# A change to a kernel

A Trainium2 kernel in raw Bass. Each change is traced through the code before it is run; then its result is given, and at the end why.

## The inputs

From the reference program:

~~~python
kernel_name = 'mk_dlrm_tower_d1_rec_r8_4e8bcf'
~~~

The reference program's inputs, by name, type and shape:

~~~text
r_gnn_feature: float32 [512, 128]
ids: int32 [512, 33]
tbl_0: float32 [1250, 128]
tbl_1: float32 [12500, 128]
tbl_2: float32 [1000, 128]
tbl_3: float32 [12500, 128]
tbl_4: float32 [1000, 128]
tbl_5: float32 [12500, 128]
tbl_6: float32 [1000, 128]
tbl_7: float32 [12500, 128]
tbl_8: float32 [125000, 128]
tbl_9: float32 [12500, 128]
tbl_10: float32 [1250, 128]
tbl_11: float32 [1000, 128]
tbl_12: float32 [1000, 128]
tbl_13: float32 [12500, 128]
tbl_14: float32 [1250, 128]
tbl_15: float32 [12500, 128]
tbl_16: float32 [1000, 128]
tbl_17: float32 [1250, 128]
tbl_18: float32 [12500, 128]
tbl_19: float32 [1250, 128]
tbl_20: float32 [1000, 128]
tbl_21: float32 [1000, 128]
tbl_22: float32 [1000, 128]
tbl_23: float32 [1000, 128]
tbl_24: float32 [1250, 128]
tbl_25: float32 [1250, 128]
tbl_26: float32 [1250, 128]
tbl_27: float32 [1250, 128]
tbl_28: float32 [1000, 128]
tbl_29: float32 [1250, 128]
tbl_30: float32 [1000, 128]
tbl_31: float32 [1250, 128]
tbl_32: float32 [1000, 128]
W_top1: float32 [384, 512]
b_top1: float32 [512]
W_top2: float32 [512, 256]
b_top2: float32 [256]
W_top3: float32 [256, 1]
L0_rec_attn_W: float32 [128, 128]
L0_rec_attn_b: float32 [128]
~~~

## The kernel

This version passes the check below. Lines that stand in the diff are not repeated here, as marked.

~~~python
from contextlib import ExitStack
import numpy as np
import concourse.bass as bass
from concourse import mybir
BATCH = 512
FIELDS = 33
DIM = 128
TILE = 128
TILES = BATCH // TILE
SHIFTS = FIELDS // 2
PAIRS = SHIFTS * FIELDS
WIDE = FIELDS + SHIFTS
QUAD = 4
QUADS = TILE // QUAD
BODIES = QUADS // 2
DIRECT = 6
SPLIT = SHIFTS - DIRECT
DCOLS = DIRECT * FIELDS
SCOLS = SPLIT * FIELDS
HALF = PAIRS // 2
BANK = 512
# ... lines 22 to 27 stand in the diff
XFIELDS = 4
PRO = 10
SIDE = 2 * GROUPS + 2
HID1 = 512
HID2 = 256
def field_attention_tower(nc, gnn, ids, tables, w1, b1, w2, b2, w3, attn_w, attn_b, out):
    f32 = mybir.dt.float32
    f32r = mybir.dt.float32r
    ALU = mybir.AluOpType
    ACT = mybir.ActivationFunctionType
    AX = mybir.AxisListType.X
    AP = bass.AP
    rows_dram = nc.dram_tensor("rows_scratch", (TILES, TILE, FIELDS * DIM), f32)
    square_dram = nc.dram_tensor("square_scratch", (TILES, TILE, SQUARE), f32)
    with ExitStack() as ctx:
        def sb(name, shape, dt=f32):
            return ctx.enter_context(nc.sbuf_tensor(name, shape, dt))
        def sem(name):
            return ctx.enter_context(nc.semaphore(name))
        ids_sb = sb("ids_sb", [128, TILES, FIELDS], mybir.dt.int32)
        rows = sb("rows", [128, FIELDS, DIM])
        stage = sb("stage", [128, XFIELDS * DIM])
        emb = [sb(f"emb{i}", [128, TILE * WIDE]) for i in range(3)]
        prod_d = sb("prod_d", [128, 2, QUAD * DCOLS])
        prod_s = sb("prod_s", [128, 2, QUAD * SCOLS])
        high = sb("high", [128, 2, QUAD * SCOLS], f32r)
        low = sb("low", [128, 2, QUAD * SCOLS], f32r)
        fm = sb("fm", [128, 2, QUAD * PAIRS])
        gnn_sb = sb("gnn_sb", [128, TILES, DIM])
        gT = sb("gT", [128, BATCH])
        diag = [sb(f"diag{i}", [128, QUADS * QUAD * 32]) for i in range(2)]
        pick = sb("pick", [128, 2, QUAD * 32])
        wn = sb("wn", [128, DIM])
        wT = sb("wT", [128, 128])
        w_hi = sb("w_hi", [128, 128], f32r)
        w_lo = sb("w_lo", [128, 128], f32r)
        ident = sb("ident", [128, 128])
        attn_b_sb = sb("attn_b_sb", [128, 1])
        scores = sb("scores", [128, PAIRS])
        expd = sb("expd", [128, PAIRS])
        neg_max = sb("neg_max", [128, 1])
        total = sb("total", [128, 1])
        inv_total = sb("inv_total", [128, 1])
        square = sb("square", [128, WIDE * FIELDS])
        folded = expd
        yrows = sb("yrows", [2 * FIELDS, YPAIRS, DIM])
        ymat = sb("ymat", [2 * FIELDS, YPAIRS, YCOLS])
        ytmp = sb("ytmp", [128, 2, YPAIRS * FIELDS])
        z_raw = sb("z_raw", [128, BATCH])
# ... lines 77 to 83 stand in the diff
        h2 = fm[:, :, :].rearrange("p a n -> p (a n)")[:, 4 * BATCH:6 * BATCH]
        y_sb = ytmp[0:1, :, :].rearrange("p h n -> p (h n)")[:, 0:BATCH]
        ps = ctx.enter_context(nc.psum_tensor("ps", [128, 4, BANK], f32))
        ps_sc = ctx.enter_context(nc.psum_tensor("ps_sc", [128, 2, BANK], f32))
        ps_y = ctx.enter_context(nc.psum_tensor("ps_y", [128, 2, BANK], f32))
        s_ids = sem("s_ids")
        s_wload = sem("s_wload")
        s_mlpload = sem("s_mlpload")
        s_ident = sem("s_ident")
        s_zero = sem("s_zero")
        s_field = [sem(f"s_field{i}") for i in range(9)]
        s_gather = sem("s_gather")
        s_rows_out = sem("s_rows_out")
        s_stage = sem("s_stage")
        s_emb = sem("s_emb")
        s_diag = sem("s_diag")
        s_pick = [sem("s_pick0"), sem("s_pick1")]
        s_split_w = sem("s_split_w")
        s_prod_d = sem("s_prod_d")
        s_prod_s = sem("s_prod_s")
        s_high = sem("s_high")
        s_low = sem("s_low")
        s_main = sem("s_main")
        s_relu = sem("s_relu")
        s_xpose = sem("s_xpose")
        s_copied = sem("s_copied")
        s_scores = sem("s_scores")
        s_sc_out = sem("s_sc_out")
        s_max = sem("s_max")
        s_exp = sem("s_exp")
        s_inv = sem("s_inv")
# ... lines 115 to 124 stand in the diff
        def segments():
            for t in range(TILES):
                for k, n in ((0, 1), (1, 1), (2, 1), (3, 1), (4, 1), (FIRST_SIDE, 1), (FIRST_SIDE + 1, 1), (FIRST_SIDE + 2, GROUPS - 2),
                             (LAST_SIDE, 1), (LAST_SIDE + 1, 1), (LAST_SIDE + 2, 1)):
                    yield t, k, n
        def run(eng, body):
            for t, k, n in segments():
                if n == 1:
                    body(t, k, k)
                else:
                    with eng.Fori(0, n) as i:
                        body(t, k + i, k)
        def wait(eng, s, v):
            if not isinstance(v, int) or v > 0:
                eng.wait_ge(s, v)
        def side_x(t, k0):
# ... lines 141 to 146 stand in the diff
            sp.dma_start(ids_sb[:, :, :], ids.rearrange("(t p) f -> p t f", p=128)).then_inc(s_ids, 16)
            sp.dma_start(wn[:, :], attn_w).then_inc(s_wload, 16)
            sp.dma_start(gnn_sb[:, :, :], gnn.rearrange("(t p) a -> p t a", p=128)).then_inc(s_wload, 16)
            sp.dma_start(attn_b_sb[:, :], attn_b.rearrange("(a o) -> a o", o=1)).then_inc(s_wload, 16)
            with nc.allow_non_contiguous_dma(reason="a few hundred words of biases and output weights"):
                sp.dma_start(w3_sb[:, :], w3.rearrange("(c p) o -> p (c o)", p=128)).then_inc(s_mlpload, 16)
                sp.dma_start(b1_sb[:, :], b1.rearrange("(c p) -> p c", p=128)).then_inc(s_mlpload, 16)
                sp.dma_start(b2_sb[:, :], b2.rearrange("(c p) -> p c", p=128)).then_inc(s_mlpload, 16)
            def pick_load(t, k, q):
                sp.wait_ge(s_diag, t + 1)
                wait(sp, s_scores, 2 * (BODIES * t + k) + q - 1)
                sp.dma_start(pick[:, q, :], diag[t % 2][:, bass.ds((2 * k + q) * 128, 128)]).then_inc(s_pick[q], 16)
            def side_loads(t, g):
                wait(sp, s_y, 2 * (GROUPS * t + g))
                for r in range(2):
                    lane = slice(FIELDS * r, FIELDS * (r + 1))
                    src = AP(tensor=rows_dram, offset=t * TILE * FIELDS * DIM + (16 * g + r) * FIELDS * DIM,
                             ap=[[DIM, FIELDS], [2 * FIELDS * DIM, YPAIRS], [1, DIM]])
                    sp.dma_start(yrows[lane, :, :], src).then_inc(s_ylo, 16)
                    src = AP(tensor=square_dram, offset=t * TILE * SQUARE + (16 * g + r) * SQUARE,
                             ap=[[FIELDS, FIELDS], [2 * SQUARE, YPAIRS], [1, FIELDS]])
                    sp.dma_start(ymat[lane, :, lane], src).then_inc(s_ylo, 16)
            def body(t, k, k0):
                pick_load(t, k, 0)
                pick_load(t, k, 1)
                if FIRST_SIDE - 1 <= k0 < LAST_SIDE and t < TILES - 1:
                    if k0 == FIRST_SIDE - 1:
                        sp.wait_ge(s_gather, 16 * FIELDS * (t + 1))
                    sp.wait_ge(s_xpose, PRO + SIDE * t + 2 * (k - FIRST_SIDE + 1))
                    if k0 == LAST_SIDE - 1:
                        sp.dma_start(stage[:, 0:DIM], rows[:, FIELDS - 1, :]).then_inc(s_stage, 16)
                    else:
                        sp.dma_start(stage[:, :], rows[:, bass.ds(XFIELDS * (k - FIRST_SIDE + 1), XFIELDS), :]
                                     .rearrange("p f d -> p (f d)")).then_inc(s_stage, 16)
                if FIRST_SIDE - 1 <= k0 < LAST_SIDE - 1 and t > 0:
                    if k0 == FIRST_SIDE - 1:
                        sp.wait_ge(s_rows_out, 16 * t)
                        sp.wait_ge(s_square_out, 32 * t)
                    side_loads(t - 1, k - FIRST_SIDE + 1)
            for t in range(TILES):
# ... lines 187 to 192 stand in the diff
                    sp.dma_start(w2_sb, w2.rearrange("(c p) n -> p c n", p=128)).then_inc(s_mlpload, 16)
                with sp.Fori(FIRST_SIDE, LAST_SIDE - 1) as k:
# ... lines 195 to 205 stand in the diff
        def _(pool):
            pool.memset(ident[:, :], 0.0).then_inc(s_ident, 1)
            pool.wait_ge(s_ident, 1)
            pool.affine_select(out=ident[:, :], in_=ident[:, :], compare_op=ALU.not_equal, fill=1.0,
                               base=0, pattern=[[-1, 128]], channel_multiplier=1).then_inc(s_ident, 1)
            def gather(t, f):
# ... lines 212 to 222 stand in the diff
            for i, s in enumerate(s_field):
                pool.wait_ge(s, 16 * min(XFIELDS, FIELDS - XFIELDS * i))
            pool.dma_start(rows_dram[0], rows[:, :, :].rearrange("p f d -> p (f d)")).then_inc(s_rows_out, 16)
            for t in range(1, TILES):
                pool.wait_ge(s_rows_out, 16 * t)
                if t == 1:
                    pool.wait_ge(s_xpose, PRO)
                else:
                    pool.wait_ge(s_stage, 16 * (GROUPS + 1) * (t - 1))
                for f in range(FIELDS):
                    gather(t, f).then_inc(s_gather, 16)
# ... lines 234 to 242 stand in the diff
            nc.vector.memset(diag[1][:, :], 0.0).then_inc(s_zero, 1)
            nc.vector.memset(square[:, :], 0.0).then_inc(s_zero, 1)
            nc.vector.memset(ymat[:, :, :], 0.0).then_inc(s_zero, 1)
            dve.wait_ge(s_split_w, 2)
            nc.vector.tensor_tensor(w_lo[:, :], wT[:, :], w_hi[:, :], ALU.subtract).then_inc(s_split_w, 1)
            def products(dst, t, k, q, first, count):
                e, row = emb[t % 3], TILE * WIDE
                at = (2 * k + q) * WIDE
                a = AP(tensor=e, offset=at, ap=[[row, 128], [32 * WIDE, QUAD], [0, count], [1, FIELDS]])
                b = AP(tensor=e, offset=at + first, ap=[[row, 128], [32 * WIDE, QUAD], [1, count], [1, FIELDS]])
                o = dst.rearrange("p (g s i) -> p g s i", g=QUAD, i=FIELDS)
                return nc.vector.tensor_tensor(o, a, b, ALU.mult)
            def low_half(n, q):
                wait(dve, s_prod_s, n + 1)
                wait(dve, s_high, n + 1)
                wait(dve, s_main, 3 * (n - 1))
                nc.vector.tensor_tensor(low[:, q, :], prod_s[:, q, :], high[:, q, :],
                                        ALU.subtract).then_inc(s_low, 1)
            def y_half(t, g, h):
                at = 2 * (GROUPS * t + g) + h
                dve.wait_ge(s_y, at + 1)
                wait(dve, s_z, at - 1)
                e = AP(tensor=emb[t % 3], offset=(16 * g + 8 * h) * WIDE,
                       ap=[[TILE * WIDE, 128], [WIDE, 8], [1, FIELDS]])
                nc.vector.tensor_tensor(ytmp[:, h, :].rearrange("p (b i) -> p b i", i=FIELDS), e,
                                        ps_y[:, h, 0:8 * FIELDS].rearrange("p (b i) -> p b i", i=FIELDS),
                                        ALU.mult).then_inc(s_ymul, 1)
                dve.wait_ge(s_ymul, at + 1)
                nc.vector.tensor_reduce(z_raw[:, bass.ds(TILE * t + 16 * g + 8 * h, 8)],
                                        ytmp[:, h, :].rearrange("p (b i) -> p b i", i=FIELDS),
                                        axis=AX, op=ALU.add).then_inc(s_z, 1)
            def softmax_max(t):
                dve.wait_ge(s_sc_out, t + 1)
                nc.vector.tensor_reduce(neg_max[:, :], scores[:, :], axis=AX, op=ALU.max,
                                        negate=True).then_inc(s_max, 1)
            def softmax_scale(t):
                dve.wait_ge(s_exp, t + 1)
                nc.vector.reciprocal(inv_total[:, :], total[:, :]).then_inc(s_inv, 1)
                dve.wait_ge(s_inv, t + 1)
                wait(dve, s_square_out, 32 * t)
                band = AP(tensor=square, offset=FIELDS,
                          ap=[[WIDE * FIELDS, 128], [FIELDS, SHIFTS], [FIELDS + 1, FIELDS]])
                nc.vector.tensor_scalar(band, expd[:, :].rearrange("p (s i) -> p s i", i=FIELDS),
                                        inv_total[:, 0:1], None, ALU.mult).then_inc(s_band, 1)
                dve.wait_ge(s_band, t + 1)
                nc.vector.tensor_tensor(folded[:, :], square[:, 0:SHIFTS * FIELDS],
                                        square[:, SQUARE:SQUARE + SHIFTS * FIELDS], ALU.add).then_inc(s_square, 1)
# ... lines 290 to 307 stand in the diff
            run(dve, body)
# ... lines 309 to 323 stand in the diff
            def make_diag(t, copied):
                act.wait_ge(s_copied, copied)
                if t >= 2:
                    for q in range(2):
                        act.wait_ge(s_pick[q], 16 * BODIES * (t - 1))
                dst = AP(tensor=diag[t % 2], offset=0, ap=[[QUADS * 128, 128], [129, QUADS], [32, QUAD]])
                src = AP(tensor=gT, offset=TILE * t, ap=[[BATCH, 128], [1, QUADS], [32, QUAD]])
                nc.scalar.activation(dst, src, ACT.Copy).then_inc(s_diag, 1)
            act.wait_ge(s_xpose, 1)
            nc.scalar.activation(wT[:, :], ps[:, 0, 0:128], ACT.Copy).then_inc(s_split_w, 1)
            nc.scalar.activation(gT[:, 0:TILE], ps[:, 0, 128:256], ACT.Copy).then_inc(s_copied, 1)
            act.wait_ge(s_split_w, 1)
            nc.scalar.activation(w_hi[:, :], wT[:, :], ACT.Copy).then_inc(s_split_w, 1)
            act.wait_ge(s_zero, 4)
            make_diag(0, 1)
# ... lines 339 to 346 stand in the diff
                if j == 0:
                    wait(act, s_scores, n - 1)
                if j == 0:
                    dst = AP(tensor=fm, offset=q * QUAD * PAIRS,
                             ap=[[2 * QUAD * PAIRS, 128], [2 * PAIRS, 2], [PAIRS, 2], [1, DCOLS]])
                    src = ps[:, 2 * slot:2 * slot + 2, 0:2 * DCOLS].rearrange("p c (g n) -> p c g n", g=2)
                else:
                    dst = AP(tensor=fm, offset=q * QUAD * PAIRS + 2 * (j - 1) * PAIRS + DCOLS,
                             ap=[[2 * QUAD * PAIRS, 128], [PAIRS, 2], [1, SCOLS]])
                    src = ps[:, 2 * slot:2 * slot + 2, 0:SCOLS]
                nc.scalar.activation(dst, src, ACT.Relu, bias=attn_b_sb[:, 0:1]).then_inc(s_relu, 1)
            def high_half(n, q):
                act.wait_ge(s_prod_s, n + 1)
                wait(act, s_main, 3 * (n - 1))
                wait(act, s_low, n - 1)
                nc.scalar.activation(high[:, q, :], prod_s[:, q, :], ACT.Copy).then_inc(s_high, 1)
            def scores_out(t):
                act.wait_ge(s_scores, QUADS * (t + 1))
                wait(act, s_exp, t)
                nc.scalar.activation(scores[:, :].rearrange("p (c n) -> p c n", c=2), ps_sc[:, :, 0:HALF],
                                     ACT.Copy).then_inc(s_sc_out, 1)
            def exponentials(t):
                act.wait_ge(s_max, t + 1)
# ... lines 370 to 400 stand in the diff
                if n == 1:
                    body(t, k, k, t if k else t - 1, (k - 1) % BODIES, (k - 1) % BODIES)
# ... lines 403 to 425 stand in the diff
            pe.wait_ge(s_wload, 48)
            nc.tensor.transpose(ps[:, 0, 0:128], wn[:, :], ident[:, :])
            nc.tensor.transpose(ps[:, 0, 128:256], gnn_sb[:, 0, :], ident[:, :]).then_inc(s_xpose, 1)
            for v in range(1, PRO):
                f, n = XFIELDS * (v - 1), min(XFIELDS, FIELDS - XFIELDS * (v - 1))
                pe.wait_ge(s_field[v - 1], 16 * n)
                if v >= 2:
                    pe.wait_ge(s_copied, v - 1)
                for c in range(n):
                    last = nc.tensor.transpose(ps[:, 2 * (v % 2), c * TILE:(c + 1) * TILE],
# ... lines 436 to 463 stand in the diff
                                                    prod_d[:, q, c * 2 * DCOLS:(c + 1) * 2 * DCOLS],
                                                    start=True, stop=True)
                    else:
                        for a, (w, p) in enumerate(((w_hi, high), (w_hi, low), (w_lo, high))):
                            for c in range(2):
                                g = 2 * (j - 1) + c
                                last = nc.tensor.matmul(ps[:, 2 * slot + c, 0:SCOLS], w[:, :],
                                                        p[:, q, g * SCOLS:(g + 1) * SCOLS],
# ... lines 472 to 488 stand in the diff
                for c in range(2):
                    for g in range(QUAD):
                        last = nc.tensor.matmul(ps_sc[32 * g:32 * g + 32, c, 0:HALF],
                                                pick[:, q, 32 * g:32 * g + 32],
                                                fm[:, q, g * PAIRS + c * HALF:g * PAIRS + (c + 1) * HALF],
                                                start=first, stop=last_quad)
                last.then_inc(s_scores, 1)
            def y_multiply(t, g, h):
                at = 2 * (GROUPS * t + g) + h
                if h == 0:
                    pe.wait_ge(s_ylo, 64 * (GROUPS * t + g + 1))
                wait(pe, s_ymul, at - 1)
                for m in range(YPAIRS // 2):
                    last = nc.tensor.matmul(ps_y[:, h, m * YCOLS:(m + 1) * YCOLS], yrows[:, YPAIRS // 2 * h + m, :],
                                            ymat[:, YPAIRS // 2 * h + m, :], start=True, stop=True)
                last.then_inc(s_y, 1)
# ... lines 505 to 547 stand in the diff
    from concourse import mybir as _mybir
    from concourse.bass_utils import run_bass_kernel_spmd as _run
    nc = _bacc.Bacc("TRN2", target_bir_lowering=False, num_devices=1)
    arrays, aps = {}, {}
    for name, value in inputs.items():
        a = _np.ascontiguousarray(value)
        arrays[f"in_{name}_dram"] = a
        aps[name] = nc.dram_tensor(f"in_{name}_dram", a.shape, _mybir.dt.from_np(a.dtype), kind="ExternalInput").ap()
    out = nc.dram_tensor("out_0_dram", (BATCH, 1), _mybir.dt.float32, kind="ExternalOutput").ap()
    field_attention_tower(nc, aps["r_gnn_feature"], aps["ids"], [aps[f"tbl_{f}"] for f in range(FIELDS)],
                          aps["W_top1"], aps["b_top1"], aps["W_top2"], aps["b_top2"], aps["W_top3"],
                          aps["L0_rec_attn_W"], aps["L0_rec_attn_b"], out)
    r = _run(nc, [arrays], core_ids=[0])
    return r.results[0]["out_0_dram"]
~~~

## The check

Each version is built for the chip and then run in the instruction-level simulator with its race detector on. The run must end, and the outputs must be finite and agree with the reference within bounds. A version can fail by a data race, a semaphore race, a deadlock, NaN or inf, wrong values, a read of memory that it has not written, or a refusal by the build. The simulator fills memory that was never written with NaN and refuses most reads of bytes that still belong to an earlier tile.

## Change 1, to the kernel above

~~~diff
--- before.py
+++ after.py
@@ -22,6 +22,8 @@
 GROUPS = 8
 YPAIRS = 8
 YCOLS = 2 * FIELDS
+TPAIRS = TILE // 4
+EARLY = BATCH - TILE
 SQUARE = FIELDS * FIELDS
 FIRST_SIDE = 5
 LAST_SIDE = FIRST_SIDE + GROUPS
@@ -77,7 +79,10 @@
         w3_sb = sb("w3_sb", [128, 2])
         b1_sb = sb("b1_sb", [128, 4])
         b2_sb = sb("b2_sb", [128, 2])
-        zT = scores[:, 0:BATCH]
+        tail_rows = [v[0:2 * FIELDS, 0:TPAIRS * DIM].rearrange("p (m d) -> p m d", d=DIM)
+                     for v in (rows[:, :, :].rearrange("p f d -> p (f d)"), emb[1])]
+        tail_mat = emb[2][0:2 * FIELDS, 0:2 * TPAIRS * YCOLS].rearrange("p (m i) -> p m i", i=YCOLS)
+        zT = emb[1][:, TPAIRS * DIM:TPAIRS * DIM + BATCH]
         w1_sb = diag[0][:, 0:3 * HID1].rearrange("p (c n) -> p c n", c=3)
         w2_sb = diag[0][:, 3 * HID1:3 * HID1 + 4 * HID2].rearrange("p (c n) -> p c n", c=4)
         h1 = fm[:, :, :].rearrange("p a n -> p (a n)")[:, 0:4 * BATCH]
@@ -115,10 +120,17 @@
         s_band = sem("s_band")
         s_square = sem("s_square")
         s_square_out = sem("s_square_out")
+        s_square_last = sem("s_square_last")
         s_ylo = sem("s_ylo")
         s_y = sem("s_y")
         s_ymul = sem("s_ymul")
         s_z = sem("s_z")
+        s_tail_rows = sem("s_tail_rows")
+        s_tail_zero = sem("s_tail_zero")
+        s_tail_mat = sem("s_tail_mat")
+        s_tail_y = sem("s_tail_y")
+        s_tail_ymul = sem("s_tail_ymul")
+        s_tail_z = sem("s_tail_z")
         s_mlp = sem("s_mlp")
         s_mlpact = sem("s_mlpact")
         s_out = sem("s_out")
@@ -141,6 +153,10 @@
             return t < TILES - 1 and FIRST_SIDE <= k0 <= LAST_SIDE
         def side_y(t, k0):
             return t > 0 and FIRST_SIDE <= k0 < LAST_SIDE
+        def store_square(eng, t, stored):
+            dst = square_dram[t]
+            eng.dma_start(dst[:, 0:SHIFTS * FIELDS], folded[:, :]).then_inc(stored, 16)
+            eng.dma_start(dst[:, SHIFTS * FIELDS:SQUARE], square[:, SHIFTS * FIELDS:SQUARE]).then_inc(stored, 16)
         block = ctx.enter_context(nc.Block())
         @block.sync
         def _(sp):
@@ -187,6 +203,14 @@
                 for k in range(FIRST_SIDE):
                     body(t, k, k)
                 if t == TILES - 1:
+                    sp.wait_ge(s_rows_out, 16 * TILES)
+                    sp.wait_ge(s_stage, 16 * (GROUPS + 1) * (TILES - 1))
+                    sp.wait_ge(s_z, 2 * GROUPS * (TILES - 2))
+                    for h in range(2):
+                        for r in range(2):
+                            src = AP(tensor=rows_dram, offset=(t * TILE + 2 * TPAIRS * h + r) * FIELDS * DIM,
+                                     ap=[[DIM, FIELDS], [2 * FIELDS * DIM, TPAIRS], [1, DIM]])
+                            sp.dma_start(tail_rows[h][FIELDS * r:FIELDS * (r + 1), :, :], src).then_inc(s_tail_rows, 16)
                     for q in range(2):
                         sp.wait_ge(s_pick[q], 16 * BODIES * t)
                     sp.dma_start(w1_sb, w1.rearrange("(c p) n -> p c n", p=128)).then_inc(s_mlpload, 16)
@@ -195,11 +219,17 @@
                     body(t, k, FIRST_SIDE)
                 for k in range(LAST_SIDE - 1, BODIES):
                     body(t, k, k)
-            sp.wait_ge(s_rows_out, 16 * TILES)
-            sp.wait_ge(s_square_out, 32 * TILES)
-            with sp.Fori(0, GROUPS) as g:
-                side_loads(TILES - 1, g)
-            sp.wait_ge(s_mlpact, 8)
+            t = TILES - 1
+            sp.wait_ge(s_square, TILES)
+            store_square(sp, t, s_square_last)
+            sp.wait_ge(s_square_last, 32)
+            sp.wait_ge(s_tail_zero, 1)
+            for r in range(2):
+                lane = slice(FIELDS * r, FIELDS * (r + 1))
+                src = AP(tensor=square_dram, offset=(t * TILE + r) * SQUARE,
+                         ap=[[FIELDS, FIELDS], [2 * SQUARE, 2 * TPAIRS], [1, FIELDS]])
+                sp.dma_start(tail_mat[lane, :, lane], src).then_inc(s_tail_mat, 16)
+            sp.wait_ge(s_mlpact, 16)
             sp.dma_start(out.rearrange("b o -> o b"), y_sb).then_inc(s_out, 16)
             sp.wait_ge(s_out, 16)
         @block.gpsimd
@@ -212,11 +242,6 @@
                 return pool.indirect_dma_start(
                     out=rows[:, f, :], out_offset=None, in_=tables[f],
                     in_offset=bass.IndirectOffsetOnAxis(ap=ids_sb[:, t, f:f + 1], axis=0))
-            def store_square(t):
-                pool.wait_ge(s_square, t + 1)
-                dst = square_dram[t].rearrange("b (j i) -> b (j i)", i=FIELDS)
-                pool.dma_start(dst[:, 0:SHIFTS * FIELDS], folded[:, :]).then_inc(s_square_out, 16)
-                pool.dma_start(dst[:, SHIFTS * FIELDS:], square[:, SHIFTS * FIELDS:SQUARE]).then_inc(s_square_out, 16)
             pool.wait_ge(s_ids, 16)
             for f in range(FIELDS):
                 gather(0, f).then_inc(s_field[f // XFIELDS], 16)
@@ -234,9 +259,12 @@
                 pool.wait_ge(s_gather, 16 * FIELDS * t)
                 pool.dma_start(rows_dram[t], rows[:, :, :].rearrange("p f d -> p (f d)")).then_inc(s_rows_out, 16)
                 if t >= 2:
-                    store_square(t - 2)
-            store_square(TILES - 2)
-            store_square(TILES - 1)
+                    pool.wait_ge(s_square, t - 1)
+                    store_square(pool, t - 2, s_square_out)
+            pool.wait_ge(s_square, TILES - 1)
+            store_square(pool, TILES - 2, s_square_out)
+            pool.wait_ge(s_z, 2 * GROUPS * (TILES - 1))
+            pool.memset(tail_mat, 0.0).then_inc(s_tail_zero, 1)
         @block.vector
         def _(dve):
             nc.vector.memset(diag[0][:, :], 0.0).then_inc(s_zero, 1)
@@ -290,18 +318,22 @@
             def body(t, k, k0):
                 if k0 == 0:
                     dve.wait_ge(s_emb, t + 1)
+                    if t == 0:
+                        dve.wait_ge(s_copied, PRO)
                 if t > 0 and k0 == 2:
                     softmax_max(t - 1)
                 if t > 0 and k0 == 3:
                     softmax_scale(t - 1)
                 for q in range(2):
                     n = 2 * (BODIES * t + k) + q
+                    if t == 0 and k0 == 0 and q == 0:
+                        products(prod_d[:, q, :], t, k, q, 1, DIRECT).then_inc(s_prod_d, 1)
                     wait(dve, s_low, n - 1)
                     products(prod_s[:, q, :], t, k, q, DIRECT + 1, SPLIT).then_inc(s_prod_s, 1)
                     if t > 0 or k0 > 0 or q > 0:
                         low_half(n - 1, 1 - q)
-                    wait(dve, s_main, 3 * (n - 2) + 1)
-                    products(prod_d[:, q, :], t, k, q, 1, DIRECT).then_inc(s_prod_d, 1)
+                        wait(dve, s_main, 3 * (n - 2) + 1)
+                        products(prod_d[:, q, :], t, k, q, 1, DIRECT).then_inc(s_prod_d, 1)
                     if t > 0 and FIRST_SIDE < k0 <= LAST_SIDE:
                         y_half(t - 1, k - FIRST_SIDE - 1, q)
             dve.wait_ge(s_zero, 4)
@@ -309,15 +341,26 @@
             low_half(2 * BODIES * TILES - 1, 1)
             softmax_max(TILES - 1)
             softmax_scale(TILES - 1)
-            with dve.Fori(0, GROUPS) as g:
-                y_half(TILES - 1, g, 0)
-                y_half(TILES - 1, g, 1)
+            for g in range(GROUPS):
+                bank = (ps_y, ps_sc)[g % 2]
+                dve.wait_ge(s_tail_y, g + 1)
+                wait(dve, s_z, 2 * GROUPS * (TILES - 1))
+                e = AP(tensor=emb[(TILES - 1) % 3], offset=16 * g * WIDE,
+                       ap=[[TILE * WIDE, 128], [8 * WIDE, 2], [WIDE, 8], [1, FIELDS]])
+                wait(dve, s_tail_z, g)
+                nc.vector.tensor_tensor(ytmp[:, :, :].rearrange("p h (b i) -> p h b i", i=FIELDS), e,
+                                        bank[:, :, 0:8 * FIELDS].rearrange("p h (b i) -> p h b i", i=FIELDS),
+                                        ALU.mult).then_inc(s_tail_ymul, 1)
+                dve.wait_ge(s_tail_ymul, g + 1)
+                nc.vector.tensor_reduce(z_raw[:, EARLY + 16 * g:EARLY + 16 * (g + 1)],
+                                        ytmp[:, :, :].rearrange("p h (b i) -> p (h b) i", i=FIELDS),
+                                        axis=AX, op=ALU.add).then_inc(s_tail_z, 1)
         @block.scalar
         def _(act):
             def emb_copy(e, f, n, src):
                 dst = AP(tensor=e, offset=f, ap=[[TILE * WIDE, 128], [1, n], [WIDE, TILE]])
-                return nc.scalar.activation(dst, src.rearrange("p (f b) -> p f b", b=TILE), ACT.Copy)
-            def emb_finish(t, copied):
+                return nc.scalar.activation(dst, src, ACT.Copy)
+            def emb_repeat(t, copied):
                 act.wait_ge(s_copied, copied)
                 v = emb[t % 3][:, :].rearrange("p (b f) -> p b f", f=WIDE)
                 nc.scalar.activation(v[:, :, FIELDS:WIDE], v[:, :, 0:SHIFTS], ACT.Copy).then_inc(s_emb, 1)
@@ -339,8 +382,10 @@
             for v in range(1, PRO):
                 f, n = XFIELDS * (v - 1), min(XFIELDS, FIELDS - XFIELDS * (v - 1))
                 act.wait_ge(s_xpose, v + 1)
-                emb_copy(emb[0], f, n, ps[:, 2 * (v % 2), 0:n * TILE]).then_inc(s_copied, 1)
-            emb_finish(0, PRO)
+                emb_copy(emb[0], f, n, ps[:, 2 * (v % 2), 0:n * TILE].rearrange("p (f b) -> p f b", b=TILE))\
+                    .then_inc(s_copied, 1)
+                if f + n == SHIFTS:
+                    emb_repeat(0, v + 1)
             act.wait_ge(s_wload, 48)
             def relu(n, q, j, slot):
                 act.wait_ge(s_main, 3 * n + j + 1)
@@ -370,31 +415,37 @@
                 wait(act, s_square_out, 32 * t)
                 nc.scalar.activation(expd[:, :], scores[:, :], ACT.Exp, bias=neg_max[:, 0:1],
                                      accum_out=total[:, 0:1]).then_inc(s_exp, 1)
-            def drain_quad(t, k, k0, q):
+            def drain_start(t, k, q):
                 n = 2 * (BODIES * t + k) + q
-                x = side_x(t, k0)
-                for j in range(3):
-                    relu(n, q, j, j % 2 if x else (3 * q + j) % 2)
-                if x:
+                relu(n, q, 0, (3 * q) % 2)
+                relu(n, q, 1, (3 * q + 1) % 2)
+            def drain_end(t, k, k0, q):
+                n = 2 * (BODIES * t + k) + q
+                slot = q % 2
+                relu(n, q, 2, slot)
+                if side_x(t, k0):
                     v = PRO + SIDE * t + 2 * (k - FIRST_SIDE) + q
                     act.wait_ge(s_xpose, v + 1)
                     if k0 < LAST_SIDE:
                         emb_copy(emb[(t + 1) % 3], XFIELDS * (k - FIRST_SIDE) + 2 * q, 2,
-                                 ps[:, 2, 0:2 * TILE]).then_inc(s_copied, 1)
+                                 ps[:, 2 * slot:2 * slot + 2, SCOLS:SCOLS + TILE]).then_inc(s_copied, 1)
                     elif q == 0:
-                        emb_copy(emb[(t + 1) % 3], FIELDS - 1, 1, ps[:, 2, 0:TILE]).then_inc(s_copied, 1)
-                        emb_finish(t + 1, v + 1)
+                        emb_copy(emb[(t + 1) % 3], FIELDS - 1, 1,
+                                 ps[:, 2 * slot:2 * slot + 1, SCOLS:SCOLS + TILE]).then_inc(s_copied, 1)
+                        emb_repeat(t + 1, v + 1)
                     else:
-                        nc.scalar.activation(gT[:, TILE * (t + 1):TILE * (t + 2)], ps[:, 2, 0:TILE],
-                                             ACT.Copy).then_inc(s_copied, 1)
+                        nc.scalar.activation(gT[:, TILE * (t + 1):TILE * (t + 2)],
+                                             ps[:, 2 * slot, SCOLS:SCOLS + TILE], ACT.Copy).then_inc(s_copied, 1)
                         make_diag(t + 1, v + 1)
             def body(t, k, k0, dt, dk, dk0):
                 for q in range(2):
                     if dt >= 0:
-                        drain_quad(dt, dk, dk0, q)
+                        drain_start(dt, dk, q)
                     if q == 0 and t > 0 and k0 == 1:
                         scores_out(t - 1)
                     high_half(2 * (BODIES * t + k) + q, q)
+                    if dt >= 0:
+                        drain_end(dt, dk, dk0, q)
                 if t > 0 and k0 == 2:
                     exponentials(t - 1)
             for t, k, n in segments():
@@ -403,23 +454,34 @@
                 else:
                     with act.Fori(0, n) as i:
                         body(t, k + i, k, t, k - 1 + i, k - 1)
-            drain_quad(TILES - 1, BODIES - 1, BODIES - 1, 0)
-            drain_quad(TILES - 1, BODIES - 1, BODIES - 1, 1)
+            for q in range(2):
+                drain_start(TILES - 1, BODIES - 1, q)
+                drain_end(TILES - 1, BODIES - 1, BODIES - 1, q)
             scores_out(TILES - 1)
+            act.wait_ge(s_mlpload, 80)
+            act.wait_ge(s_z, 2 * GROUPS * (TILES - 1))
+            nc.scalar.activation(zT[:, 0:EARLY], z_raw[:, 0:EARLY], ACT.Copy, scale=100.0).then_inc(s_mlpact, 1)
             exponentials(TILES - 1)
-            act.wait_ge(s_z, 2 * GROUPS * TILES)
-            nc.scalar.activation(zT[:, :], z_raw[:, :], ACT.Copy, scale=100.0).then_inc(s_mlpact, 1)
-            act.wait_ge(s_mlpload, 80)
-            for m in range(4):
-                act.wait_ge(s_mlp, m + 1)
-                nc.scalar.activation(h1[:, m * BATCH:(m + 1) * BATCH], ps[:, m, :], ACT.Relu,
-                                     bias=b1_sb[:, m:m + 1]).then_inc(s_mlpact, 1)
-            for m in range(2):
-                act.wait_ge(s_mlp, 5 + m)
-                nc.scalar.activation(h2[:, m * BATCH:(m + 1) * BATCH], ps_sc[:, m, :], ACT.Relu,
-                                     bias=b2_sb[:, m:m + 1]).then_inc(s_mlpact, 1)
+            def hidden1(c0, n, done, bank):
+                for m in range(4):
+                    act.wait_ge(s_mlp, done + m + 1)
+                    nc.scalar.activation(h1[:, m * BATCH + c0:m * BATCH + c0 + n], bank(m), ACT.Relu,
+                                         bias=b1_sb[:, m:m + 1]).then_inc(s_mlpact, 1)
+            def hidden2(c0, n, done, bank):
+                for m in range(2):
+                    act.wait_ge(s_mlp, done + m + 1)
+                    nc.scalar.activation(h2[:, m * BATCH + c0:m * BATCH + c0 + n], bank(m), ACT.Relu,
+                                         bias=b2_sb[:, m:m + 1]).then_inc(s_mlpact, 1)
+            hidden1(0, EARLY, 0, lambda m: ps[:, m, 0:EARLY])
+            hidden2(0, EARLY, 4, lambda m: ps[:, m, 0:EARLY])
             act.wait_ge(s_mlp, 7)
-            nc.scalar.activation(y_sb, ps_y[0:1, 0, :], ACT.Copy).then_inc(s_mlpact, 1)
+            act.wait_ge(s_tail_z, GROUPS)
+            nc.scalar.activation(zT[:, EARLY:BATCH], z_raw[:, EARLY:BATCH], ACT.Copy, scale=100.0).then_inc(s_mlpact, 1)
+            nc.scalar.activation(y_sb[:, 0:EARLY], ps[0:1, 2, 0:EARLY], ACT.Copy).then_inc(s_mlpact, 1)
+            hidden1(EARLY, TILE, 7, lambda m: ps[:, 3, m * TILE:(m + 1) * TILE])
+            hidden2(EARLY, TILE, 11, lambda m: ps[:, 0, m * TILE:(m + 1) * TILE])
+            act.wait_ge(s_mlp, 14)
+            nc.scalar.activation(y_sb[:, EARLY:BATCH], ps[0:1, 1, 0:TILE], ACT.Copy).then_inc(s_mlpact, 1)
         @block.tensor
         def _(pe):
             pe.wait_ge(s_ident, 2)
@@ -436,28 +498,21 @@
                                                rows[:, f + c, :], ident[:, :])
                 last.then_inc(s_xpose, 1)
             pe.wait_ge(s_split_w, 3)
-            def multiply(t, k, k0, q):
+            def multiply(t, k, k0, q, steps):
                 n = 2 * (BODIES * t + k) + q
-                x = side_x(t, k0)
-                for j in range(3):
+                for j in steps:
                     m = 3 * n + j
-                    slot = j % 2 if x else (3 * q + j) % 2
+                    slot = (3 * q + j) % 2
                     if j == 0:
                         pe.wait_ge(s_prod_d, n + 1)
                     if j == 1:
                         pe.wait_ge(s_low, n + 1)
-                    if x and j == 0:
-                        pe.wait_ge(s_relu, m)
-                    elif x and j == 1:
-                        pe.wait_ge(s_relu, m - 1)
+                    if j < 2 and t == 0 and k0 == 0 and q == 0:
+                        pe.wait_ge(s_copied, PRO)
+                    elif j < 2 or not side_x(t, k0):
+                        wait(pe, s_relu, m - 1)
+                    if j == 1 and t < TILES - 1 and FIRST_SIDE <= k0 <= LAST_SIDE + 1 and (q == 0 or k0 <= LAST_SIDE):
                         pe.wait_ge(s_copied, PRO + SIDE * t + 2 * (k - FIRST_SIDE) + q)
-                    elif k0 == LAST_SIDE + 1 and t < TILES - 1 and q == 0 and j < 2:
-                        pe.wait_ge(s_relu, m if j == 0 else m - 1)
-                        pe.wait_ge(s_copied, PRO + SIDE * (t + 1))
-                    elif t == 0 and k0 == 0 and q == 0 and j < 2:
-                        pe.wait_ge(s_copied, PRO)
-                    else:
-                        pe.wait_ge(s_relu, m - 1)
                     if j == 0:
                         for c in range(2):
                             last = nc.tensor.matmul(ps[:, 2 * slot + c, 0:2 * DCOLS], wT[:, :],
@@ -472,17 +527,18 @@
                                                         start=(a == 0), stop=(a == 2))
                     last.then_inc(s_main, 1)
             def transposes(t, k, k0, q):
-                pe.wait_ge(s_relu, 3 * (2 * (BODIES * t + k) + q) + 2)
+                slot = q % 2
+                pe.wait_ge(s_relu, 3 * (2 * (BODIES * t + k) + q) + 1)
                 if q == 0:
                     pe.wait_ge(s_stage, 16 * ((GROUPS + 1) * t + k - FIRST_SIDE + 1))
                 if k0 < LAST_SIDE:
                     for c in range(2):
-                        last = nc.tensor.transpose(ps[:, 2, c * TILE:(c + 1) * TILE],
+                        last = nc.tensor.transpose(ps[:, 2 * slot + c, SCOLS:SCOLS + TILE],
                                                    stage[:, (2 * q + c) * DIM:(2 * q + c + 1) * DIM], ident[:, :])
                 elif q == 0:
-                    last = nc.tensor.transpose(ps[:, 2, 0:TILE], stage[:, 0:DIM], ident[:, :])
+                    last = nc.tensor.transpose(ps[:, 2 * slot, SCOLS:SCOLS + TILE], stage[:, 0:DIM], ident[:, :])
                 else:
-                    last = nc.tensor.transpose(ps[:, 2, 0:TILE], gnn_sb[:, t + 1, :], ident[:, :])
+                    last = nc.tensor.transpose(ps[:, 2 * slot, SCOLS:SCOLS + TILE], gnn_sb[:, t + 1, :], ident[:, :])
                 last.then_inc(s_xpose, 1)
             def score(n, q, first, last_quad):
                 pe.wait_ge(s_relu, 3 * n + 3)
@@ -505,43 +561,66 @@
             def body(t, k, k0):
                 for q in range(2):
                     n = 2 * (BODIES * t + k) + q
-                    multiply(t, k, k0, q)
-                    if side_x(t, k0):
-                        transposes(t, k, k0, q)
+                    multiply(t, k, k0, q, (0, 1))
                     if t > 0 or k0 > 0 or q > 0:
                         pe.wait_ge(s_pick[1 - q], 16 * (BODIES * t + k + q))
                         first = k0 == 0 and q == 1
                         if first and t > 0:
                             pe.wait_ge(s_sc_out, t)
                         score(n - 1, 1 - q, first, k0 == 0 and q == 0)
+                    if side_x(t, k0):
+                        transposes(t, k, k0, q)
+                    multiply(t, k, k0, q, (2,))
                     if side_y(t, k0):
                         y_multiply(t - 1, k - FIRST_SIDE, q)
             run(pe, body)
             pe.wait_ge(s_pick[1], 16 * BODIES * TILES)
             score(2 * BODIES * TILES - 1, 1, False, True)
-            with pe.Fori(0, GROUPS) as g:
-                y_multiply(TILES - 1, g, 0)
-                y_multiply(TILES - 1, g, 1)
+            def layer1(c0, n, bank):
+                for m in range(4):
+                    for c, rhs in enumerate((gT, zT, gT)):
+                        last = nc.tensor.matmul(bank(m), w1_sb[:, c, m * 128:(m + 1) * 128], rhs[:, c0:c0 + n],
+                                                start=(c == 0), stop=(c == 2))
+                    last.then_inc(s_mlp, 1)
+            def layer2(m, c0, n, bank):
+                for c in range(4):
+                    last = nc.tensor.matmul(bank(m), w2_sb[:, c, m * 128:(m + 1) * 128],
+                                            h1[:, c * BATCH + c0:c * BATCH + c0 + n], start=(c == 0), stop=(c == 3))
+                last.then_inc(s_mlp, 1)
+            def layer3(c0, n, bank):
+                for c in range(2):
+                    last = nc.tensor.matmul(bank, w3_sb[:, c:c + 1], h2[:, c * BATCH + c0:c * BATCH + c0 + n],
+                                            start=(c == 0), stop=(c == 1))
+                last.then_inc(s_mlp, 1)
             pe.wait_ge(s_mlpload, 80)
             pe.wait_ge(s_mlpact, 1)
-            for m in range(4):
-                for c, rhs in enumerate((gT, zT, gT)):
-                    last = nc.tensor.matmul(ps[:, m, :], w1_sb[:, c, m * 128:(m + 1) * 128], rhs[:, :],
-                                            start=(c == 0), stop=(c == 2))
-                last.then_inc(s_mlp, 1)
+            pe.wait_ge(s_relu, 3 * QUADS * TILES)
+            layer1(0, EARLY, lambda m: ps[:, m, 0:EARLY])
+            pe.wait_ge(s_tail_rows, 64)
+            pe.wait_ge(s_tail_mat, 32)
+            pe.wait_ge(s_sc_out, TILES)
+            for g in range(GROUPS):
+                bank = (ps_y, ps_sc)[g % 2]
+                wait(pe, s_tail_ymul, g - 1)
+                for m in range(YPAIRS):
+                    at = YPAIRS * g + m
+                    c, h = m % (YPAIRS // 2), m // (YPAIRS // 2)
+                    last = nc.tensor.matmul(bank[:, h, c * YCOLS:(c + 1) * YCOLS],
+                                            tail_rows[at // TPAIRS][:, at % TPAIRS, :], tail_mat[:, at, :],
+                                            start=True, stop=True)
+                last.then_inc(s_tail_y, 1)
+                if g in (2, 4):
+                    pe.wait_ge(s_mlpact, 5)
+                    layer2((g - 2) // 2, 0, EARLY, lambda m: ps[:, m, 0:EARLY])
+            pe.wait_ge(s_mlpact, 7)
+            layer3(0, EARLY, ps[0:1, 2, 0:EARLY])
+            pe.wait_ge(s_mlpact, 8)
+            layer1(EARLY, TILE, lambda m: ps[:, 3, m * TILE:(m + 1) * TILE])
+            pe.wait_ge(s_mlpact, 13)
             for m in range(2):
-                pe.wait_ge(s_sc_out, TILES)
-                for c in range(4):
-                    pe.wait_ge(s_mlpact, 2 + c)
-                    last = nc.tensor.matmul(ps_sc[:, m, :], w2_sb[:, c, m * 128:(m + 1) * 128],
-                                            h1[:, c * BATCH:(c + 1) * BATCH], start=(c == 0), stop=(c == 3))
-                last.then_inc(s_mlp, 1)
-            pe.wait_ge(s_ymul, 2 * GROUPS * TILES)
-            for c in range(2):
-                pe.wait_ge(s_mlpact, 6 + c)
-                last = nc.tensor.matmul(ps_y[0:1, 0, :], w3_sb[:, c:c + 1], h2[:, c * BATCH:(c + 1) * BATCH],
-                                        start=(c == 0), stop=(c == 1))
-            last.then_inc(s_mlp, 1)
+                layer2(m, EARLY, TILE, lambda m: ps[:, 0, m * TILE:(m + 1) * TILE])
+            pe.wait_ge(s_mlpact, 15)
+            layer3(EARLY, TILE, ps[0:1, 1, 0:TILE])
 def kernel(**inputs):
     import numpy as _np
     import concourse.bacc as _bacc
~~~

### Trace

1. Hunks in order.
- Constants: TPAIRS=32, EARLY=384.
- Views: `tail_rows` over `rows` and emb[1], `tail_mat` over emb[2], `zT` moved to emb[1].
- New semaphores: `s_square_last` and six `s_tail_*`.
- `store_square` is shared by Pool and SP.
- SP: tail row loads at t=3, last square store, tail_mat loads, final wait 16.
- Pool: loop stores, memset of tail_mat.
- DVE: n=0 product order, and a tail over ps_y/ps_sc.
- ACT: emb_repeat, drain_start/drain_end, MLP split into early and late columns.
- PE: multiply in steps, transposes into columns SCOLS and up of ps, tail groups, layers split in two.

2. Views. An emb row holds 128*49=6272 words. tail_rows uses 0..4095, zT 4096..4607, and tail_mat 64*66=4224. `rows` holds 33*128=4224. All fit, and zT is disjoint from tail_rows[1].

3. Do the tail row loads overwrite live data? SP waits `s_rows_out, 16 * TILES` (tile 3 is in DRAM), `s_stage, 16 * (GROUPS + 1) * (TILES - 1)` = 432 (every stage copy has read rows) and `s_z` ≥ 32 (y of tiles 0 and 1 is done, so emb[1] is dead). Tile 3 uses emb[0]. These waits order the loads.

4. tail_mat: Pool memsets after `s_z` ≥ 48, when tile 2's y work has finished with emb[2]. SP then waits `s_tail_zero` before filling the two diagonal blocks, and PE waits `s_tail_mat, 32` and `s_tail_rows, 64`, both full totals. All 66 partitions are written. Pair `at` holds samples 2at and 2at+1 in both operands: rows offset 64h+2m+r, square offset 2m+r. The indices agree.

5. Square stores: `s_square_out` ends at 96 for tiles 0 to 2. Exponentials(3) and softmax_scale(3) wait at most 96, so moving tile 3's store to `s_square_last` starves nobody. SP stores after `s_square` ≥ 4 and reads back only after 32.

6. First DVE trip: prod_d(0) is issued before prod_s(0), then skipped under the `if`. `s_copied, PRO` = 10 covers all copies, since emb_repeat(0) now runs at v=4 (f+n=16=SHIFTS) with s_copied ≥ 5. Fields 0..15 are present by then, so the repeat reads written data.

7. Main loop banks. Take n with q=0: j=0 uses slot 0, j=1 slot 1, j=2 slot 0; for q=1 it is 1,0,1. Transposes go to slot q, columns 330..457, after `s_relu` ≥ 3n+1, when relu 0 has left that slot. Could the next quad overwrite them before the copy? Its j=1 uses that slot and waits s_relu 3n+3 and `s_copied` = PRO+18t+2(k-5)+q, for k 5 through 14 with q=0. All earlier copies are counted. The other slot's j=0 waits 3n+2. ACT's reads of a bank are thus over before PE returns to it. The j=2 start clears bits only, so the transposed data stays.

8. Cycle check, middle trip n: PE j=1 of n needs drain_end(n-1), which ACT reaches after high(n+1). That needs prod_s(n+1) and s_main 3n. PE's j=2 of n-1 needs only relu 0 and 1 of n-1, given by drain_start(n-1), which precedes high(n+1). The scores_out trip: PE score N-1 needs drain_end(N-1), which ACT does one body earlier. No cycle.

9. Tail y loop. g alternates ps_y and ps_sc. Before g=0, `s_mlpact, 1` follows ACT's wait on s_z 48, so DVE is out of ps_y; before g=1, `s_sc_out, TILES` frees ps_sc. For g≥2, `s_tail_ymul, g - 1` means group g-2 has been multiplied. DVE waits `s_tail_z, g` before reusing ytmp. The free shape 2x8x33 has three dimensions, as in products. y_sb lies in ytmp, but ACT waits `s_tail_z, GROUPS` first.

10. mlpact count: zT 1, hidden1 2..5, hidden2 6..7, late zT 8, y_sb 9, hidden1 10..13, hidden2 14..15, last 16. PE waits 5, 7, 8, 13, 15 and SP 16: all reachable. s_mlp: early layer1 1..4, layer2 5 and 6, layer3 7, late layer1 8..11, layer2 12 and 13, layer3 14. The h1 and h2 late columns are disjoint from the early ones.

11. Banks of the early MLP: layer1 m writes bank m while ACT reads bank m-1: separate banks. Layer2 waits mlpact 5, after all four reads. Layer3 uses bank 2 while y_sb reads it only after s_mlp 7; late layer1 goes to bank 3.

12. Banks of the late MLP. PE runs `layer1(EARLY, TILE, lambda m: ps[:, 3, m * TILE:(m + 1) * TILE])`: all four m land in bank 3, partitions 0..127, and each ends with its own `s_mlp` increment. ACT runs `act.wait_ge(s_mlp, done + m + 1)`, so m=0 reads bank 3 columns 0..127 at s_mlp ≥ 8. PE has no wait between m=0 and m=1: after 8 it starts three matmuls into bank 3 columns 128..255. Is anything holding PE? The only wait ahead is `s_mlpact, 8`, and the next, 13, comes after all four. Nothing orders ACT's read of m against PE's writes of m+1.

13. Different columns do not help: the Trainium skill's PSUM page says two engines in the same bank and quadrant collide even at disjoint columns, raising PSUM_COLLISION with no arbitration. ACT has only the short y_sb copy between mlpact 8 and its wait, while PE has twelve fp32 matmuls, so the overlap is expected on ordinary timing. Late layer2 repeats it in bank 0: m=0 increments s_mlp to 12, ACT's hidden2 reads columns 0..127, and PE goes straight on to columns 128..255.

14. Weighing: addresses, counts and the rest of the ordering close. The fault that stands is the unordered ACT read and PE write in bank 3, then in bank 0. Values would be right if byte ranges alone were compared, which leaves some chance of passing. The forecast is a data race by PSUM bank conflict, met first at late layer1.

Verdict before the run: it fails with a data race (chance of passing: 36 in 100).

### Result

The version failed with a data race.

~~~text
PsumBankConflict: PSUM bank conflict (core 0): Activation READ(ps) and the earlier PE WRITE(ps) both use PSUM bank 3, partitions 0-31, and nothing orders them: the earlier instruction is PE instruction #3243 and engine Activation is only synchronized with PE instructions through #3234.
Prior Instruction I-6802 :  PE Matmult out=[dt.float32@ps_set+1920:[[2048, 128], [1, 128]]] in=[dt.float32@gT_set+384:[[512, 128], [1, 128]], dt.float32@diag0_set+1408:[[4096, 128], [1, 128]]] start_tensor_calc=False stop_tensor_calc=True tile_size=(128, 128) tile_position=(0, 0)  update:S[s_mlp]++1
Current Instruction I-3660 : ACT Activation wait:S[s_mlp]>=8 out=[dt.float32@fm_set+384:[[4224, 128], [1, 128]]] in=[dt.float32@ps_set+1536:[[2048, 128], [1, 128]], dt.float32@b1_sb_set:[[4, 128], [1, 1]], 1, 0] func=ActivationFunctionType.Relu  update:S[s_mlpact]++1
~~~

## Trying a fix

Step 12 found this: PE #3243 writes bank 3 at word 480, late layer1's m=1 block; ACT I-3660 reads word 384 at s_mlp>=8, knowing PE only through #3234. ACT must wait for each whole layer, 11 and 13; the second mends the same slip in bank 0.

~~~diff
--- before.py
+++ after.py
@@ -479,5 +479,7 @@
             nc.scalar.activation(zT[:, EARLY:BATCH], z_raw[:, EARLY:BATCH], ACT.Copy, scale=100.0).then_inc(s_mlpact, 1)
             nc.scalar.activation(y_sb[:, 0:EARLY], ps[0:1, 2, 0:EARLY], ACT.Copy).then_inc(s_mlpact, 1)
+            act.wait_ge(s_mlp, 11)
             hidden1(EARLY, TILE, 7, lambda m: ps[:, 3, m * TILE:(m + 1) * TILE])
+            act.wait_ge(s_mlp, 13)
             hidden2(EARLY, TILE, 11, lambda m: ps[:, 0, m * TILE:(m + 1) * TILE])
             act.wait_ge(s_mlp, 14)
~~~

PE reaches s_mlp 11 after only s_mlpact 8, and 13 after s_mlpact 13, so neither wait can close a cycle. ACT then reads bank 3 and bank 0 after PE's last write there, and PE's next writes go to other banks behind its waits 13 and 15. No count changes and no space is added. The remaining risk is a fault in the short stretch after the reported read, or in the values, which the first stop hid. Chance of passing: 89 in 100.

The patched version passed the check.

The run confirms that the two waits together close the reported conflict and let every later access pass; neither was tested alone, and the patched version was not run on a chip. They cure the fault and give up ACT's overlap with the later groups of each layer. The cause misreads the offsets: "word 480, late layer1's m=1 block" should be word 1920 = 1536 + 384, m=3, and ACT reads word 1536, not 384.

## Why change 1 failed

The rule comes from the message and from the Trainium skill's PSUM page: two engines on one bank and quadrant collide whatever the columns, so an increment for one column slice does not free the bank while other slices are still to be written.

The kernel before the change used `ps[:, m, :]` and `ps_sc[:, m, :]`, one bank per group. On a chip, an overlap of the two accesses in time would do harm: that page reports `PSUM_COLLISION`, with colliding reads mostly wrong (not run).

The trace in hindsight. Step 12 decided it, with step 13 supplying the bank rule.

One step is false. Step 8 says j=2 of n-1 "needs only relu 0 and 1 of n-1". The order needs only relu 0 of that quad: `s_relu` ≥ m-1 = 3(n-1)+1, or, on a trip with transposes, the same count waited for there. Its finding of no cycle is unaffected.

Step 13's expected overlap was a timing guess; the check reports missing order.

The second pair, late `layer2` in bank 0, was not reached by the message; it follows from the same form of code, and the patched version orders it with the wait for 13.

To carry over. When a change packs several matmul groups into column slices of one PSUM bank, check that each read by another engine is ordered against every write to that bank in the same quadrants, not only against its own slice: either the reader waits for the last group written there, or the later groups wait until the read is done.
